# A change to a kernel

A Trainium2 kernel in raw Bass. Each change is traced through the code before it is run; then its result is given, and at the end why.

## The inputs

From the reference program:

~~~python
kernel_name = 'mk_pixart_seq_d4_seqx_r4_c07a1e'
~~~

The reference program's inputs, by name, type and shape:

~~~text
x: float32 [16, 256, 256]
cond_1024: float32 [16, 256]
ctx_1024: float32 [16, 120, 256]
L0_xcond_adaln_w: float32 [256, 1536]
L0_xcond_adaln_b: float32 [1536]
L0_xcond_qkv_w: float32 [256, 768]
L0_xcond_qkv_b: float32 [768]
L0_xcond_sa_proj_w: float32 [256, 256]
L0_xcond_sa_proj_b: float32 [256]
L0_xcond_q_w: float32 [256, 256]
L0_xcond_q_b: float32 [256]
L0_xcond_kv_w: float32 [256, 512]
L0_xcond_kv_b: float32 [512]
L0_xcond_ca_proj_w: float32 [256, 256]
L0_xcond_ca_proj_b: float32 [256]
L0_xcond_fc1_w: float32 [256, 1024]
L0_xcond_fc1_b: float32 [1024]
L0_xcond_fc2_w: float32 [1024, 256]
L0_xcond_fc2_b: float32 [256]
L1_xcond_Wq: float32 [256, 256]
L1_xcond_bq: float32 [256]
L1_xcond_Wkv: float32 [256, 512]
L1_xcond_bkv: float32 [512]
L1_xcond_Wp: float32 [256, 256]
L1_xcond_bp: float32 [256]
L1_xcond_Wss_q: float32 [256, 512]
L1_xcond_bss_q: float32 [512]
L1_xcond_Wss_kv: float32 [256, 512]
L1_xcond_bss_kv: float32 [512]
L2_xcond_ada_w: float32 [256, 1536]
L2_xcond_ada_b: float32 [1536]
L2_xcond_qkv_w: float32 [256, 768]
L2_xcond_qkv_b: float32 [768]
L2_xcond_self_o_w: float32 [256, 256]
L2_xcond_self_o_b: float32 [256]
L2_xcond_norm2_g: float32 [256]
L2_xcond_norm2_b: float32 [256]
L2_xcond_q_w: float32 [256, 256]
L2_xcond_q_b: float32 [256]
L2_xcond_kv_w: float32 [256, 512]
L2_xcond_kv_b: float32 [512]
L2_xcond_cross_o_w: float32 [256, 256]
L2_xcond_cross_o_b: float32 [256]
L2_xcond_mlp_w1: float32 [256, 1024]
L2_xcond_mlp_b1: float32 [1024]
L2_xcond_mlp_w2: float32 [1024, 256]
L2_xcond_mlp_b2: float32 [256]
L3_xcond_W_mod: float32 [256, 1536]
L3_xcond_b_mod: float32 [1536]
L3_xcond_W_qkv: float32 [256, 768]
L3_xcond_b_qkv: float32 [768]
L3_xcond_W_proj: float32 [256, 256]
L3_xcond_b_proj: float32 [256]
L3_xcond_W_qc: float32 [256, 256]
L3_xcond_b_qc: float32 [256]
L3_xcond_W_kvc: float32 [256, 512]
L3_xcond_b_kvc: float32 [512]
L3_xcond_W_cproj: float32 [256, 256]
L3_xcond_b_cproj: float32 [256]
L3_xcond_W_mlp1: float32 [256, 1024]
L3_xcond_b_mlp1: float32 [1024]
L3_xcond_W_mlp2: float32 [1024, 256]
L3_xcond_b_mlp2: float32 [256]
~~~

## The kernel

This version passes the check below. Parts that the changes do not touch are left out, as marked.

~~~python
from contextlib import ExitStack
import numpy as np
import concourse.bass as bass
from concourse import mybir
F32 = mybir.dt.float32
F32R = mybir.dt.float32r
ALU = mybir.AluOpType
ACT = mybir.ActivationFunctionType
AX = mybir.AxisListType
P = 128
D = 256
KC = D // P
H = 16
HD = D // H
NT = 256
TT = NT // P
S = 120
MLP = 4 * D
MC = MLP // P
QUAD = 4
SLOT = 1024
BANK = 512
SLOTS = 3
SCALE = HD ** -0.5
LO_ROW = 64
MAX_ROW = 96
STACK_ROWS = MAX_ROW + 2
FULL = (True, False, True, True)
EPS = (1e-6, 1e-5, 1e-6, 1e-6)
CTX_LN = (False, True, False, True)
LAYERS = 4
def head_of(j):
    return (j % 2) * (H // 2) + j // 2
OFF_PE = ("ld", "N", "NC", "ST")
CROSS_ATT = ["S0", "S1", "S2", "M0", "S3", "T0", "M1", "T1", "PV0", "T2", "PV1", "T3", "PV2", "PV3", "O1", "O2",
             "PR"]
L1_FIRST = ["C", "KV", "LN", "Q"]
def role_steps(layer, role):
    if FULL[layer]:
        words = [word.split(".") for word in BODY]
        return [step for r, step in words if r == role and step not in OFF_PE]
    return [] if role == "E" else L1_FIRST + CROSS_ATT
COST = {"LN": 0.4, "QK": 3.5, "V": 1.8, "C": 0.2, "KV": 2.0, "Q": 1.8, "S": 0.45, "M": 0.1, "T": 0.45,
        "PV": 0.55, "O1": 0.9, "O2": 0.4, "PR": 1.8, "H": 3.5, "F2": 7.0, "ld": 0.0, "ST": 0.0, "N": 0.0,
        "NC": 0.0}
def cost(step):
    return COST[step] if step in COST else COST[step.rstrip("01234567")]
def merge(a, b):
    total = [sum(cost(e[2]) for e in x) or 1 for x in (a, b)]
    at = [0.0, 0.0]
    out, i, j = [], 0, 0
    while i < len(a) or j < len(b):
        if j >= len(b) or (i < len(a) and at[0] / total[0] <= at[1] / total[1]):
            out.append(a[i])
            at[0] += cost(a[i][2])
            i += 1
        else:
            out.append(b[j])
            at[1] += cost(b[j][2])
            j += 1
    return out
BODY = """
E.ld E.N G.ld G.N G.NC
F.LN F.QK F.V G.C G.KV G.LN G.Q E.LN E.H0
F.S0 F.S1 E.H1 F.S2 F.S3 F.S4 F.M0 F.S5 E.F2 E.ST
F.T0 F.S6 F.T1 F.PV0 F.S7 F.T2 F.PV1 F.M1 G.S0 F.T3 F.PV2 G.S1 F.T4 F.PV3 F+.ld F+.N
G.S2 G.M0 F.T5 F.PV4 G.S3 F.T6 F.PV5 G.M1 F.T7 F.PV6 G.T0 F.PV7
F.O1 G.T1 G.PV0 F.O2 G.T2 G.PV1 F.PR G.T3 G.PV2 G.PV3 G.O1 G.O2 G.PR
""".split()
AHEAD = {"F+": 3, "F": 2, "G": 1, "E": 0}
def turn(layer, i, nb):
    out = []
    for word in BODY:
        role, step = word.split(".")
        if 0 <= i + AHEAD[role] < nb:
            out.append((role[0], layer, step, i + AHEAD[role]))
    return out
def entries(role, layer, steps, n):
    return [(role, layer, s, n) for s in steps]
def segments(nb):
    pairs = nb // 2
    out = [("pre", 0), ("weights", 0), ("mlp", 0)]
    def run(steps):
        out.append(("run", steps))
    def loop(count, steps):
        if count > 0:
            out.append(("loop", count, steps))
    for i in (-3, -2, -1, 0):
        run(turn(0, i, nb))
    loop(nb - 4, turn(0, 1, nb))
    run(turn(0, nb - 3, nb))
    first, second, early = L1_FIRST, CROSS_ATT + ["ST"], ["ld", "N", "NC"]
    def second_of(role, n):
        half = entries(role, 1, second, n)
        return half[:8] + entries(role, 1, early, n + 1) + half[8:] if n + 1 < pairs else half
    def pair(n):
        return merge(second_of("F", n), entries("G", 1, first, n)) + \
            merge(entries("F", 1, first, n + 1), second_of("G", n))
    out.append(("pre", 1))
    run(merge(turn(0, nb - 2, nb), entries("F", 1, early, 0)))
    run(merge(turn(0, nb - 1, nb), entries("F", 1, first, 0)) + entries("G", 1, early, 0))
    out.append(("weights", 2))
    out.append(("mlp", 2))
    run(pair(0))
    loop(pairs - 3, pair(1))
    if pairs > 2:
        run(pair(pairs - 2))
    run(merge(second_of("F", pairs - 1), entries("G", 1, first, pairs - 1)))
    out.append(("pre", 2))
    run(merge(second_of("G", pairs - 1), turn(2, -3, nb) + turn(2, -2, nb)))
    run(turn(2, -1, nb))
    loop(nb - 3, turn(2, 0, nb))
    run(turn(2, nb - 3, nb))
    out.append(("pre", 3))
    run(merge(turn(2, nb - 2, nb), turn(3, -3, nb) + turn(3, -2, nb)))
    out.append(("weights", 3))
    run(merge(turn(2, nb - 1, nb), turn(3, -1, nb)))
    out.append(("mlp", 3))
    loop(nb - 3, turn(3, 0, nb))
    for i in (nb - 3, nb - 2, nb - 1):
        run(turn(3, i, nb))
    return out
class Signal:
    def __init__(self, sem, steps, batches, by=1):
        self.sem, self.by = sem, by
        self.steps = [list(steps(layer)) for layer in range(LAYERS)]
        self.base = [0]
        for layer in range(LAYERS):
            self.base.append(self.base[-1] + by * len(self.steps[layer]) * batches[layer])
    def after(self, layer, step, n, nth=-1):
        at = [i for i, s in enumerate(self.steps[layer]) if s == step][nth]
        return n * (self.by * len(self.steps[layer])) + (self.base[layer] + self.by * (at + 1))
    def before(self, layer, n):
        if not self.steps[layer]:
            return self.base[layer]
        return n * (self.by * len(self.steps[layer])) + self.base[layer]
    def wait_before(self, eng, layer, n):
        value = self.before(layer, n)
        if not isinstance(value, int) or value > 0:
            eng.wait_ge(self.sem, value)
def numbered(name, steps):
    return [s for s in steps if s.startswith(name) and s[len(name):].isdigit()]
def places(steps):
    users = [e[:3] for e in steps if e[2] not in OFF_PE and not e[2].startswith("PV")]
    return {e: i % SLOTS for i, e in enumerate(users)}
def walk(eng, program, handler, at_pre=None, at_weights=None, at_mlp=None):
    for seg in program:
        if seg[0] == "pre":
            if at_pre:
                at_pre(seg[1])
        elif seg[0] == "weights":
            if at_weights:
                at_weights(seg[1])
        elif seg[0] == "mlp":
            if at_mlp:
                at_mlp(seg[1])
        elif seg[0] == "run":
            place = places(seg[1])
            for role, layer, step, n in seg[1]:
                handler(role, layer, step, n, False, place.get((role, layer, step)))
        elif seg[1] > 0:
            place = places(seg[2])
            with eng.Fori(0, seg[1]) as it:
                for role, layer, step, dn in seg[2]:
                    handler(role, layer, step, it + dn, True, place.get((role, layer, step)))
def build_program(nc, a, out, nb=16):
    program = segments(nb)
    ctx = ExitStack()
    with ctx:
        def sb(name, shape, dt=F32):
            return ctx.enter_context(nc.sbuf_tensor(name, shape, dt))
        def scratch(name, shape):
            return nc.dram_tensor(name, shape, F32, kind="Internal").ap()
# ... lines 174 to 184 left out
        w_cp = sb("w_cp", [P, KC, D])
        w_fc1 = sb("w_fc1", [P, KC, MLP])
        w_fc2 = sb("w_fc2", [P, MC, D])
# ... lines 188 to 201 left out
        x_stage = {"F": sb("x_stage", [P, TT, D]), "G": x["E"]}
# ... lines 203 to 215 left out
        gate_now = {r: sb(f"gate_now_{r}", [P, 2, D]) for r in "FE"}
        gated = {r: sb(f"gated_{r}", [P, TT, D]) for r in "FE"}
# ... lines 218 to 224 left out
        k_stack = {"F": sb("k_stack_F", [P, H * NT]), "G": sb("k_stack_G", [P, H * S])}
# ... lines 226 to 233 left out
        o_norm = {"F": sb("o_norm_F", [P, TT, D]), "G": x_hat["G"]}
        o_t = x_t
        h_t = sb("h_t", [P, MC, NT])
        bias_rows = probs["F"][0]
        gate_sb = probs["F"][1]
        slot = [ctx.enter_context(nc.psum_tensor(f"slot{i}", [P, SLOT], F32)) for i in range(SLOTS)]
        o_acc = {r: ctx.enter_context(nc.psum_tensor(f"o_acc_{r}", [P, BANK], F32)) for r in "FG"}
        def batches(role):
            return [(nb if FULL[m] else nb // 2) for m in range(LAYERS)]
        def signal(name, steps, by=1):
            made = {}
            for r in "FGE":
                used = any(steps(m, r) for m in range(LAYERS))
                made[r] = Signal(ctx.enter_context(nc.semaphore(f"{name}_{r}")) if used else None,
                                 lambda m, r=r: steps(m, r), batches(r), by)
            return made
        def only(*names):
            return lambda m, r: [s for s in role_steps(m, r) if s in names]
        def norms(m, r):
            if not FULL[m]:
                return [] if r == "E" else ["N", "NC"]
            return ["N", "NC"] if r == "G" and CTX_LN[m] else ["N"]
        def loads_x(m, r):
            return r == "F" or (r == "G" and not FULL[m])
        def out_banks(m, r):
            if r == "E":
                return []
            return ["PV3", "PV7"] if FULL[m] and r == "F" else ["PV1", "PV3"]
        psum_ready = signal("psum_ready", lambda m, r: role_steps(m, r))
# ... lines 263 to 279 left out
        max_parts_ready = signal("max_parts_ready", lambda m, r: numbered("M", role_steps(m, r)))
        r_den_ready = signal("r_den_ready", only("O1"))
        o_norm_ready = signal("o_norm_ready", only("O1"))
        gated_ready = signal("gated_ready", lambda m, r: {"F": ["PR"], "G": [], "E": ["F2"]}[r] if FULL[m] else [])
        x_cross_ready = signal("x_cross_ready", lambda m, r: ["PR"] if FULL[m] and r == "G" else [])
        rstd_ready = signal("rstd_ready", norms)
        x_biased = signal("x_biased", lambda m, r: [s for s in norms(m, r) if s == "N"])
        x_mid_ready = signal("x_mid_ready", lambda m, r: ["PR"] if FULL[m] and r == "F" else [])
        x_new_ready = signal("x_new_ready", lambda m, r: (["F2"] if r == "E" else []) if FULL[m] else
                             ([] if r == "E" else ["PR"]))
        x_loaded = signal("x_loaded", lambda m, r: ["ld"] if loads_x(m, r) else [], 16)
        gate_step = {"F": "LN", "E": "ld"}
        gate_loaded = signal("gate_loaded", lambda m, r: [gate_step[r]] if FULL[m] and r in gate_step else [], 16)
# ... lines 293 to 299 left out
        cond_loaded = ctx.enter_context(nc.semaphore("cond_loaded"))
        silu_step = ctx.enter_context(nc.semaphore("silu_step"))
        silu_exp = ctx.enter_context(nc.semaphore("silu_exp"))
        silu_psum = ctx.enter_context(nc.semaphore("silu_psum"))
        const_ready = ctx.enter_context(nc.semaphore("const_ready"))
        ident_zero = ctx.enter_context(nc.semaphore("ident_zero"))
        ident_ready = ctx.enter_context(nc.semaphore("ident_ready"))
        rows_loaded = ctx.enter_context(nc.semaphore("rows_loaded"))
        ada_loaded = ctx.enter_context(nc.semaphore("ada_loaded"))
        bias_spread = ctx.enter_context(nc.semaphore("bias_spread"))
        gate_bias_loaded = ctx.enter_context(nc.semaphore("gate_bias_loaded"))
        wf_loaded = ctx.enter_context(nc.semaphore("wf_loaded"))
        wg_loaded = ctx.enter_context(nc.semaphore("wg_loaded"))
        we_loaded = ctx.enter_context(nc.semaphore("we_loaded"))
        pre_psum = ctx.enter_context(nc.semaphore("pre_psum"))
        cols_ready = ctx.enter_context(nc.semaphore("cols_ready"))
        mods_ready = ctx.enter_context(nc.semaphore("mods_ready"))
        gate_ready = ctx.enter_context(nc.semaphore("gate_ready"))
        gate_times_bias = ctx.enter_context(nc.semaphore("gate_times_bias"))
        gate_stored = ctx.enter_context(nc.semaphore("gate_stored"))
        CONSTS = 1 + 3 + 2 * 5
        def name(m, full_names, l1):
            return a[{0: f"L0_xcond_{full_names[0]}", 2: f"L2_xcond_{full_names[1]}",
                      3: f"L3_xcond_{full_names[2]}"}[m] if m != 1 else f"L1_xcond_{l1}"]
        def w(m, key):
            table = {
                "ada_w": ("adaln_w", "ada_w", "W_mod"), "ada_b": ("adaln_b", "ada_b", "b_mod"),
                "qkv_w": ("qkv_w", "qkv_w", "W_qkv"), "qkv_b": ("qkv_b", "qkv_b", "b_qkv"),
                "proj_w": ("sa_proj_w", "self_o_w", "W_proj"), "proj_b": ("sa_proj_b", "self_o_b", "b_proj"),
                "q_w": ("q_w", "q_w", "W_qc"), "q_b": ("q_b", "q_b", "b_qc"),
                "kv_w": ("kv_w", "kv_w", "W_kvc"), "kv_b": ("kv_b", "kv_b", "b_kvc"),
                "cp_w": ("ca_proj_w", "cross_o_w", "W_cproj"), "cp_b": ("ca_proj_b", "cross_o_b", "b_cproj"),
                "fc1_w": ("fc1_w", "mlp_w1", "W_mlp1"), "fc1_b": ("fc1_b", "mlp_b1", "b_mlp1"),
                "fc2_w": ("fc2_w", "mlp_w2", "W_mlp2"), "fc2_b": ("fc2_b", "mlp_b2", "b_mlp2"),
            }
            return name(m, table[key], None)
        l1 = {k: a[f"L1_xcond_{k}"] for k in ("Wq", "bq", "Wkv", "bkv", "Wp", "bp", "Wss_q", "bss_q", "Wss_kv",
                                              "bss_kv")}
        COL = {"ada": 0, "qkv": 12, "q": 18, "kv": 20, "fc1": 24, "gamma": 32, "beta": 34}
        COL1 = {"ada": 0, "q": 8, "kv": 10}
        def row_vectors(m):
            if not FULL[m]:
                return [(0, l1["bss_q"]), (4, l1["bss_kv"]), (COL1["q"], l1["bq"]), (COL1["kv"], l1["bkv"])]
            v = [(COL["ada"], w(m, "ada_b")), (COL["qkv"], w(m, "qkv_b")), (COL["q"], w(m, "q_b")),
                 (COL["kv"], w(m, "kv_b")), (COL["fc1"], w(m, "fc1_b"))]
            if m == 2:
                v += [(COL["gamma"], a["L2_xcond_norm2_g"]), (COL["beta"], a["L2_xcond_norm2_b"])]
            return v
        def n_rows(m):
            return max(at + v.shape[0] // P for at, v in row_vectors(m))
        def col(m, key, i):
            at = (COL if FULL[m] else COL1)[key] + i
            return cols[m % 2][:, at:at + 1]
        def mod_sources(m):
            starts = (256, 0, 1024, 768) if FULL[m] else (0, 256, 512, 768)
            return [s + P * c for s in starts for c in range(KC)]
        def rows_done(m):
            return 16 * sum(len(row_vectors(i)) for i in range(m + 1))
        ADA_DMAS = [1, 2, 1, 1]
        def ada_done(m):
            return 16 * sum(ADA_DMAS[:m + 1])
        SPREAD = [3, 2, 3, 3]
        def spread_done(m):
            return 16 * sum(SPREAD[:m + 1])
        WF_DMAS = [2, 3, 2, 2]
        def wf_done(m):
            return 16 * sum(WF_DMAS[:m + 1])
        PRE_PSUM = [3, 2, 3, 3]
        def pre_done(m, k):
            return sum(PRE_PSUM[:m]) + k
        FULL_BEFORE = [sum(FULL[:m]) for m in range(LAYERS + 1)]
        def stack_source(dram, part, width):
            return dram.rearrange("(h d) e w -> e d h w", d=HD)[part]
        def hat_of(r, m):
            return x_hat["E" if r == "G" and not FULL[m] else r]
        def is_self(m, r):
            return FULL[m] and r == "F"
        def parts_of(r, m, step, here):
            for c in range(KC):
                if step == "QK":
                    yield slot[here][:, c * NT:(c + 1) * NT], col(m, "qkv", c), q_parts[r], c
                    yield slot[here][:, BANK + c * NT:BANK + (c + 1) * NT], col(m, "qkv", KC + c), k_parts, c
                elif step == "Q":
                    yield slot[here][:, c * NT:(c + 1) * NT], col(m, "q", c), q_parts[r], c
                else:
                    yield slot[here][:, c * S:(c + 1) * S], col(m, "kv", c), kc_parts[r], c
        block = ctx.enter_context(nc.Block())
        @block.sync
        def _(sp):
            def weight(dst, src, sem, chunks=KC):
                sp.dma_start(dst, src.rearrange("(k p) n -> p k n", k=chunks)).then_inc(sem, 16)
            def load_ada(m):
                if FULL[m]:
                    weight(w_ada[:, :, :], w(m, "ada_w"), ada_loaded)
                else:
                    weight(w_ada[:, :, 0:2 * D], l1["Wss_q"], ada_loaded)
                    weight(w_ada[:, :, 2 * D:4 * D], l1["Wss_kv"], ada_loaded)
            def pre(m):
# ... lines 398 to 409 left out
                        sp.wait_ge(psum_ready["F"].sem, psum_ready["F"].after(m - 1, prev, last))
# ... lines 411 to 414 left out
                if m > 0:
                    if FULL[m - 1]:
                        sp.wait_ge(psum_ready["F"].sem, psum_ready["F"].after(m - 1, "V", nb - 1))
                    else:
                        for r in "FG":
                            sp.wait_ge(psum_ready[r].sem, psum_ready[r].after(m - 1, "Q", nb // 2 - 1))
                if FULL[m]:
                    weight(w_qkv[:, :, :], w(m, "qkv_w"), wf_loaded)
# ... lines 423 to 430 left out
                for tile, v in spread:
                    sp.dma_start(tile[m % 2][:, :], v.unsqueeze(0).to_broadcast([P, D])).then_inc(bias_spread, 16)
                if FULL[m]:
                    sp.wait_ge(gate_times_bias, FULL_BEFORE[m] + 1)
# ... lines 435 to 438 left out
            def weights_g(m):
                if m > 0:
                    prev = 0 if m == 2 else m - 1
                    sp.wait_ge(psum_ready["G"].sem, psum_ready["G"].after(prev, "PR", nb - 1))
                weight(w_kv2[:, :, :], w(m, "kv_w"), wg_loaded)
                weight(w_q2[:, :, :], w(m, "q_w"), wg_loaded)
                weight(w_cp[:, :, :], w(m, "cp_w"), wg_loaded)
            def weights_e(m):
                if m > 0:
                    prev = 0 if m == 2 else m - 1
                    sp.wait_ge(psum_ready["E"].sem, psum_ready["E"].after(prev, "F2", nb - 1))
                weight(w_fc1[:, :, :], w(m, "fc1_w"), we_loaded)
                weight(w_fc2[:, :, :], w(m, "fc2_w"), we_loaded, MC)
            def batch(r, m, n):
                return n if FULL[m] else 2 * n + (r == "G")
            def handler(r, m, step, n, looping, here):
                b = batch(r, m, n)
                if FULL[m] and step == gate_step.get(r):
                    g = 0 if r == "F" else 2
                    gate_src = gate_rows[m][bass.ds(b, 1), g:g + 2, :].to_broadcast([P, 2, D])
                    (x_mid_ready if r == "F" else x_new_ready)[r].wait_before(sp, m, n)
                    sp.wait_ge(gate_stored, 16 * (FULL_BEFORE[m] + 1))
                    sp.dma_start(gate_now[r][:, :, :], gate_src).then_inc(gate_loaded[r].sem, 16)
                if step == "ld":
                    if loads_x(m, r):
                        x_src = x_in[m][bass.ds(b, 1)].rearrange("o (t p) d -> p (o t) d", p=P)
                        x_biased[r].wait_before(sp, m, n)
                        if r == "G":
                            x_new_ready["E"].wait_before(sp, m, 0)
                        if m > 0:
                            if looping:
# ... lines 470 to 513 left out
                        .then_inc(max_row_loaded[h][r].sem, 16)
                elif step == "ST":
                    b = batch(r, m, n)
                    after = "F2" if FULL[m] else "PR"
                    dst = x_out[m][bass.ds(b, 1)].rearrange("o (t p) d -> p (o t) d", p=P)
                    sp.wait_ge(x_new_ready[r].sem, x_new_ready[r].after(m, after, n))
                    sp.dma_start(dst, x_new[r][:, :, :]).then_inc(x_stored[r].sem, 16)
            walk(sp, program, handler, pre, weights_g, weights_e)
# ... lines 522 to 524 left out
        def _(pool):
            nc.gpsimd.memset(ident[:, :], 0.0).then_inc(ident_zero, 1)
            pool.wait_ge(ident_zero, 1)
            nc.gpsimd.affine_select(out=ident[:, :], in_=ident[:, :], compare_op=ALU.not_equal, fill=1.0, base=0,
                                    pattern=[[-1, P]], channel_multiplier=1).then_inc(ident_ready, 1)
# ... lines 530 to 542 left out
            def rstd_of(r, m, step, n):
                pool.wait_ge(var_ready[r].sem, var_ready[r].after(m, step, n))
                if step == "NC":
                    nc.gpsimd.tensor_tensor(c_rstd[r][0:S, :], c_var_eps[r][0:S, :], minus_half[0:S, 0:1], ALU.pow)\
                        .then_inc(rstd_ready[r].sem, 1)
                else:
                    nc.gpsimd.tensor_tensor(rstd[r][:, :], var_eps[r][:, :], minus_half[:, :], ALU.pow)\
                        .then_inc(rstd_ready[r].sem, 1)
            def pre_add(r, m, n):
                pool.wait_ge(x_hat_ready[r].sem, x_hat_ready[r].after(m, "N", n))
# ... lines 553 to 561 left out
                if FULL[m] and r != "G":
                    pool.wait_ge(gate_loaded[r].sem, gate_loaded[r].after(m, gate_step[r], n))
                    bias = gate_now[r][:, 1:2, :].to_broadcast([P, TT, D])
                else:
                    pool.wait_ge(bias_spread, spread_done(m))
                    bias = cp_bias[m % 2][:, :].unsqueeze(1).to_broadcast([P, TT, D])
                nc.gpsimd.tensor_tensor(x[r][:, :, :], src[:, :, :], bias, ALU.add).then_inc(x_biased[r].sem, 1)
            def handler(r, m, step, n, looping, here):
                if step == "N" or (step == "NC" and CTX_LN[m]):
                    rstd_of(r, m, step, n)
                if step == ("LN" if loads_x(m, r) else "N"):
                    pre_add(r, m, n)
                if step == "PR" and FULL[m] and r == "F":
                    pool.wait_ge(gated_ready[r].sem, gated_ready[r].after(m, "PR", n))
                    pool.wait_ge(x_biased[r].sem, x_biased[r].after(m, "N", n))
                    x_biased["G"].wait_before(pool, m, n)
                    if not looping:
                        x_stored["F"].wait_before(pool, m, 0)
                    nc.gpsimd.tensor_tensor(x_mid[:, :, :], x["F"][:, :, :], gated["F"][:, :, :], ALU.add)\
                        .then_inc(x_mid_ready[r].sem, 1)
                elif step == "F2":
                    pool.wait_ge(gated_ready[r].sem, gated_ready[r].after(m, "F2", n))
                    pool.wait_ge(x_biased[r].sem, x_biased[r].after(m, "N", n))
                    x_stored[r].wait_before(pool, m, n)
                    if not looping:
                        x_stored["G"].wait_before(pool, m, 0)
                    nc.gpsimd.tensor_tensor(x_new["E"][:, :, :], x["E"][:, :, :], gated["E"][:, :, :], ALU.add)\
                        .then_inc(x_new_ready[r].sem, 1)
            walk(pool, program, handler)
        @block.vector
        def _(dve):
            def pre(m):
                if m == 0:
                    dve.wait_ge(silu_exp, 1)
                    nc.vector.tensor_scalar(cond_e[:, :], cond_e[:, :], 1.0, None, ALU.add).then_inc(silu_step, 1)
                    dve.wait_ge(silu_step, 1)
                    nc.vector.reciprocal(cond_e[:, :], cond_e[:, :]).then_inc(silu_step, 1)
                    dve.wait_ge(silu_step, 2)
                    nc.vector.tensor_tensor(cond[:, :], cond[:, :], cond_e[:, :], ALU.mult).then_inc(silu_step, 1)
                    dve.wait_ge(silu_psum, 1)
                    nc.vector.tensor_copy(silu_t[:, :, :].rearrange("p k b -> p (k b)"), o_acc["F"][:, 0:KC * nb])\
                        .then_inc(silu_step, 1)
                dve.wait_ge(pre_psum, pre_done(m, 1))
                nc.vector.tensor_copy(cols[m % 2][:, 0:n_rows(m)], o_acc["F"][:, 0:n_rows(m)])\
# ... lines 606 to 610 left out
                    last = nc.vector.tensor_scalar(mods[m % 2][:, :, j], o_acc["F"][:, 64 + nb * j:64 + nb * (j + 1)],
                                                   col(m, "ada", src // P), one, ALU.add, ALU.add)
# ... lines 613 to 617 left out
                        last = nc.vector.tensor_tensor(gate_sb[0:nb, 2 * g, :], o_acc["F"][0:nb, g * D:(g + 1) * D],
                                                       bias_rows[0:nb, 2 * g, :], ALU.add)
# ... lines 620 to 627 left out
                    dve.wait_ge(context_loaded[r].sem, context_loaded[r].after(m, "ld", n))
# ... lines 629 to 636 left out
                        dve.wait_ge(x_cross_ready["G"].sem, x_cross_ready["G"].after(m, "PR", n))
                    elif FULL[m] and r == "G":
                        dve.wait_ge(x_mid_ready["F"].sem, x_mid_ready["F"].after(m, "PR", n))
                    else:
                        dve.wait_ge(x_loaded[r].sem, x_loaded[r].after(m, "ld", n))
# ... lines 642 to 655 left out
            def low_parts(r, m, step, n, here):
                dve.wait_ge(hi_ready[r].sem, hi_ready[r].after(m, step, n))
                for src, bias, tile, c in parts_of(r, m, step, here):
                    last = nc.vector.scalar_tensor_tensor(out=tile[:, 1, c, :].bitcast(F32R), in0=src, scalar=bias,
                                                          in1=tile[:, 0, c, :], op0=ALU.add, op1=ALU.subtract)
                last.then_inc(lo_ready[r].sem, 1)
            def handler(r, m, step, n, looping, here):
# ... lines 663 to 729 left out
                elif step == "PR":
                    dve.wait_ge(psum_ready[r].sem, psum_ready[r].after(m, step, n))
                    src = slot[here][:, 0:TT * D].rearrange("p (t d) -> p t d", t=TT)
                    if FULL[m] and r == "F":
                        dve.wait_ge(gate_loaded[r].sem, gate_loaded[r].after(m, gate_step[r], n))
                        nc.vector.tensor_tensor(gated[r][:, :, :], src, gate_now[r][:, 0:1, :].to_broadcast([P, TT, D]),
                                                ALU.mult).then_inc(gated_ready[r].sem, 1)
                    else:
                        dve.wait_ge(x_biased[r].sem, x_biased[r].after(m, "N", n))
# ... lines 739 to 741 left out
                        else:
                            x_stored[r].wait_before(dve, m, n)
                            x_biased["G"].wait_before(dve, m, 0)
                            x_stored["E"].wait_before(dve, m, 0)
                            nc.vector.tensor_tensor(x_new[r][:, :, :], src, x[r][:, :, :], ALU.add)\
                                .then_inc(x_new_ready[r].sem, 1)
                elif step == "F2":
                    dve.wait_ge(psum_ready[r].sem, psum_ready[r].after(m, step, n))
                    dve.wait_ge(gate_loaded[r].sem, gate_loaded[r].after(m, gate_step[r], n))
                    x_new_ready[r].wait_before(dve, m, n)
                    nc.vector.tensor_tensor(gated[r][:, :, :],
                                            slot[here][:, 0:TT * D].rearrange("p (t d) -> p t d", t=TT),
                                            gate_now[r][:, 0:1, :].to_broadcast([P, TT, D]), ALU.mult)\
                        .then_inc(gated_ready[r].sem, 1)
            walk(dve, program, handler, pre)
        @block.scalar
        def _(act):
            def pre(m):
                if m == 0:
                    act.wait_ge(cond_loaded, 16)
                    nc.scalar.activation(cond_e[:, :], cond[:, :], ACT.Exp, scale=-1.0).then_inc(silu_exp, 1)
            def handler(r, m, step, n, looping, here):
                if here is not None:
                    ps = slot[here]
                if step == "LN":
                    act.wait_ge(psum_ready[r].sem, psum_ready[r].after(m, step, n))
                    plain = FULL[m] and r == "G"
                    if not plain:
                        act.wait_ge(mod_ready[r].sem, mod_ready[r].after(m, "ld", n))
                    elif m == 2 and not looping:
                        act.wait_ge(cols_ready, m + 1)
# ... lines 773 to 790 left out
                        act.wait_ge(mod_ready[r].sem, mod_ready[r].after(m, "ld", n))
# ... lines 792 to 839 left out
        def _(pe):
            mm = nc.tensor.matmul
            def transpose(dst, src, rows_in):
                return nc.tensor.transpose(dst, src, ident[0:rows_in, 0:rows_in])
            def release(r, m, step, n=None, before=False):
# ... lines 845 to 861 left out
                    s = o_t_ready
                elif step[0] == "H":
                    s = h_ready
                elif step == "F2" or (step == "PR" and is_self(m, r)):
                    s = gated_ready
                else:
                    s = x_cross_ready if FULL[m] else x_new_ready
# ... lines 869 to 872 left out
            last_user = {}
            def pre(m):
                pre_bank = o_acc["F"]
                if m == 0:
# ... lines 877 to 884 left out
                    pe.wait_ge(o_raw_ready["F"].sem,
                               o_raw_ready["F"].after(m - 1, end, (nb if FULL[m - 1] else nb // 2) - 1))
# ... lines 887 to 899 left out
                            last = mm(pre_bank[0:nb, g * D:(g + 1) * D], silu_t[:, k, :],
                                      w_ada[:, k, at:at + D], start=k == 0, stop=k == KC - 1)
                    last.then_inc(pre_psum, 1)
            def weights_wait(r, m, looping):
                if looping:
                    return
                if r == "F" or not FULL[m]:
                    pe.wait_ge(wf_loaded, wf_done(m))
                else:
                    sem, dmas = (we_loaded, 2) if r == "E" else (wg_loaded, 3)
                    pe.wait_ge(sem, 16 * dmas * (FULL_BEFORE[m] + 1))
            def handler(r, m, step, n, looping, here):
                if step in OFF_PE:
# ... lines 913 to 923 left out
                    pe.wait_ge(x_hat_ready[r].sem, x_hat_ready[r].after(m, "N", n))
# ... lines 925 to 928 left out
                elif step == "C":
                    if CTX_LN[m]:
                        pe.wait_ge(x_hat_ready[r].sem, x_hat_ready[r].after(m, "NC", n))
                    else:
                        pe.wait_ge(context_loaded[r].sem, context_loaded[r].after(m, "ld", n))
                    src = (context_hat if CTX_LN[m] else context)[r]
                    for k in range(KC):
                        last = transpose(ps[:, k * S:(k + 1) * S], src[0:S, k * P:(k + 1) * P], S)
                elif step in ("QK", "Q"):
                    weights_wait(r, m, looping)
                    pe.wait_ge(x_t_ready[r].sem, x_t_ready[r].after(m, "LN", n))
                    weight = w_q2 if FULL[m] and r == "G" else w_qkv
                    for c in range(4 if step == "QK" else 2):
# ... lines 942 to 947 left out
                            last = mm(ps[:, t * D:(t + 1) * D], x_t[r][:, k, t * P:(t + 1) * P],
                                      w_qkv[:, k, 2 * D:3 * D], start=k == 0, stop=k == KC - 1)
                elif step == "KV":
                    weights_wait(r, m, looping)
                    pe.wait_ge(context_t_ready[r].sem, context_t_ready[r].after(m, "C", n))
                    weight, at = (w_kv2, 0) if FULL[m] else (w_qkv, D)
                    for c in range(KC):
# ... lines 955 to 1017 left out
                elif step == "O2":
                    pe.wait_ge(o_norm_ready[r].sem, o_norm_ready[r].after(m, "O1", n))
                    for k in range(KC):
                        for t in range(TT):
                            last = transpose(ps[:, k * NT + t * P:k * NT + (t + 1) * P],
                                             o_norm[r][:, t, k * P:(k + 1) * P], P)
                elif step == "PR":
                    pe.wait_ge(o_t_ready[r].sem, o_t_ready[r].after(m, "O2", n))
                    weight = w_cp if FULL[m] and r == "G" else w_proj[m % 2]
                    for t in range(TT):
                        for k in range(KC):
                            last = mm(ps[:, t * D:(t + 1) * D], o_t[r][:, k, t * P:(t + 1) * P], weight[:, k, :],
                                      start=k == 0, stop=k == KC - 1)
                elif step[0] == "H":
                    pe.wait_ge(x_t_ready[r].sem, x_t_ready[r].after(m, "LN", n))
                    weights_wait(r, m, looping)
                    for i in range(4):
                        c = 4 * int(step[1:]) + i
                        for k in range(KC):
                            last = mm(ps[:, i * NT:(i + 1) * NT], w_fc1[:, k, c * P:(c + 1) * P], x_t[r][:, k, :],
                                      start=k == 0, stop=k == KC - 1)
                elif step == "F2":
                    pe.wait_ge(h_ready[r].sem, h_ready[r].after(m, "H1", n))
                    for t in range(TT):
                        for k in range(MC):
                            last = mm(ps[:, t * D:(t + 1) * D], h_t[:, k, t * P:(t + 1) * P], w_fc2[:, k, :],
                                      start=k == 0, stop=k == MC - 1)
                last.then_inc(psum_ready[r].sem, 1)
            loop_last, loop_dn = {}, {}
            for seg in program:
# ... lines 1048 to 1066 left out
_OUTS = [((16, 256, 256), 'float32')]
def kernel(**inputs):
# ... lines 1069 to 1074 left out
    for name, value in inputs.items():
        a = _np.ascontiguousarray(value)
        arrays[f"in_{name}_dram"] = a
        aps[name] = nc.dram_tensor(f"in_{name}_dram", a.shape, _mybir.dt.from_np(a.dtype), kind="ExternalInput").ap()
    out = nc.dram_tensor("out_0_dram", _OUTS[0][0], _mybir.dt.from_np(_np.dtype(_OUTS[0][1])),
# ... lines 1080 to 1084 left out
~~~

## The check

Each version is built for the chip and then run in the instruction-level simulator with its race detector on. The run must end, and the outputs must be finite and agree with the reference within bounds. A version can fail by a data race, a semaphore race, a deadlock, NaN or inf, wrong values, a read of memory that it has not written, or a refusal by the build. The simulator fills memory that was never written with NaN and refuses most reads of bytes that still belong to an earlier tile.

## Change 1, to the kernel above

~~~diff
--- before.py
+++ after.py
@@ -32,16 +32,13 @@
 def head_of(j):
     return (j % 2) * (H // 2) + j // 2
 OFF_PE = ("ld", "N", "NC", "ST")
-CROSS_ATT = ["S0", "S1", "S2", "M0", "S3", "T0", "M1", "T1", "PV0", "T2", "PV1", "T3", "PV2", "PV3", "O1", "O2",
-             "PR"]
-L1_FIRST = ["C", "KV", "LN", "Q"]
 def role_steps(layer, role):
-    if FULL[layer]:
-        words = [word.split(".") for word in BODY]
-        return [step for r, step in words if r == role and step not in OFF_PE]
-    return [] if role == "E" else L1_FIRST + CROSS_ATT
+    if not FULL[layer]:
+        return [] if role == "E" else [w[2:] for who in "YX" for w in HALF if w[0] == who]
+    words = [word.split(".") for word in BODY]
+    return [step for who in (role + "+", role) for r, step in words if r == who and step not in OFF_PE]
 COST = {"LN": 0.4, "QK": 3.5, "V": 1.8, "C": 0.2, "KV": 2.0, "Q": 1.8, "S": 0.45, "M": 0.1, "T": 0.45,
-        "PV": 0.55, "O1": 0.9, "O2": 0.4, "PR": 1.8, "H": 3.5, "F2": 7.0, "ld": 0.0, "ST": 0.0, "N": 0.0,
+        "PV": 0.55, "O1": 0.9, "O2": 0.4, "PR": 1.8, "H": 3.5, "F20": 3.5, "F21": 3.5, "ld": 0.0, "ST": 0.0, "N": 0.0,
         "NC": 0.0}
 def cost(step):
     return COST[step] if step in COST else COST[step.rstrip("01234567")]
@@ -60,14 +57,17 @@
             j += 1
     return out
 BODY = """
-E.ld E.N G.ld G.N G.NC
-F.LN F.QK F.V G.C G.KV G.LN G.Q E.LN E.H0
-F.S0 F.S1 E.H1 F.S2 F.S3 F.S4 F.M0 F.S5 E.F2 E.ST
-F.T0 F.S6 F.T1 F.PV0 F.S7 F.T2 F.PV1 F.M1 G.S0 F.T3 F.PV2 G.S1 F.T4 F.PV3 F+.ld F+.N
-G.S2 G.M0 F.T5 F.PV4 G.S3 F.T6 F.PV5 G.M1 F.T7 F.PV6 G.T0 F.PV7
-F.O1 G.T1 G.PV0 F.O2 G.T2 G.PV1 F.PR G.T3 G.PV2 G.PV3 G.O1 G.O2 G.PR
+F.S0 G.T0 F.S1 G.T1 G.PV0 F.S2 G.T2 G.PV1 F.S3 G.T3 G.PV2 F.S4 G.PV3 F.M0 F.S5 F.S6 G.O1 F.T0 F.S7 G.O2
+F.T1 F.PV0 F.T2 G.PR F.PV1 F.M1
+E.ld E.N G+.ld G+.NC G+.N F.T3 F.PV2 G+.C F.T4 F.PV3 G+.KV F+.ld F+.N F.T5 F.PV4 E.LN G+.LN F.T6 F.PV5 F.T7
+E.H0 F.PV6 F.PV7 G+.Q F.O1 E.H1 F.O2 E.F20 F.PR
+F+.LN G+.S0 F+.QK G+.S1 F+.V G+.S2 E.F21 E.ST G+.M0 G+.S3 G+.M1
 """.split()
-AHEAD = {"F+": 3, "F": 2, "G": 1, "E": 0}
+AHEAD = {"F+": 3, "F": 2, "G+": 1, "G": 0, "E": 0}
+HALF = """
+Y.C Y.LN X.M0 X.M1 Y.Q Y.KV X.T0 X.T1 X.PV0 X.T2 X.PV1 X.T3 X.PV2 X.PV3 Y.S0 X.O1 Y.S1 X.O2 Y.S2 X.PR Y.S3
+""".split()
+EARLY_AT = 9
 def turn(layer, i, nb):
     out = []
     for word in BODY:
@@ -79,45 +79,55 @@
     return [(role, layer, s, n) for s in steps]
 def segments(nb):
     pairs = nb // 2
-    out = [("pre", 0), ("weights", 0), ("mlp", 0)]
+    out = []
     def run(steps):
         out.append(("run", steps))
     def loop(count, steps):
         if count > 0:
             out.append(("loop", count, steps))
-    for i in (-3, -2, -1, 0):
+    def full_turns(layer):
+        run(turn(layer, 0, nb))
+        loop(nb - 4, turn(layer, 1, nb))
+        run(turn(layer, nb - 3, nb))
+    def early(role, n):
+        return entries(role, 1, ("ld", "N", "NC"), n)
+    def half(x, xn, y, yn):
+        steps = []
+        for at, word in enumerate(HALF):
+            if at == EARLY_AT and xn is not None and xn + 1 < pairs:
+                steps += early(x, xn + 1)
+            who, n = (x, xn) if word[0] == "X" else (y, yn)
+            if n is not None and n < pairs:
+                steps.append((who, 1, word[2:], n))
+        return steps + ([(x, 1, "ST", xn)] if xn is not None else [])
+    out += [("pre", 0), ("weights", 0), ("mlp", 0)]
+    for i in (-3, -2, -1):
         run(turn(0, i, nb))
-    loop(nb - 4, turn(0, 1, nb))
-    run(turn(0, nb - 3, nb))
-    first, second, early = L1_FIRST, CROSS_ATT + ["ST"], ["ld", "N", "NC"]
-    def second_of(role, n):
-        half = entries(role, 1, second, n)
-        return half[:8] + entries(role, 1, early, n + 1) + half[8:] if n + 1 < pairs else half
-    def pair(n):
-        return merge(second_of("F", n), entries("G", 1, first, n)) + \
-            merge(entries("F", 1, first, n + 1), second_of("G", n))
+    full_turns(0)
     out.append(("pre", 1))
-    run(merge(turn(0, nb - 2, nb), entries("F", 1, early, 0)))
-    run(merge(turn(0, nb - 1, nb), entries("F", 1, first, 0)) + entries("G", 1, early, 0))
+    run(merge(turn(0, nb - 2, nb), early("F", 0)))
+    run(merge(turn(0, nb - 1, nb), half(None, None, "F", 0)) + early("G", 0))
     out.append(("weights", 2))
     out.append(("mlp", 2))
-    run(pair(0))
-    loop(pairs - 3, pair(1))
+    run(half("F", 0, "G", 0) + half("G", 0, "F", 1))
+    loop(pairs - 3, half("F", 1, "G", 1) + half("G", 1, "F", 2))
     if pairs > 2:
-        run(pair(pairs - 2))
-    run(merge(second_of("F", pairs - 1), entries("G", 1, first, pairs - 1)))
+        run(half("F", pairs - 2, "G", pairs - 2) + half("G", pairs - 2, "F", pairs - 1))
+    run(half("F", pairs - 1, "G", pairs - 1))
     out.append(("pre", 2))
-    run(merge(second_of("G", pairs - 1), turn(2, -3, nb) + turn(2, -2, nb)))
+    run(merge(half("G", pairs - 1, None, None), turn(2, -3, nb) + turn(2, -2, nb)))
     run(turn(2, -1, nb))
-    loop(nb - 3, turn(2, 0, nb))
-    run(turn(2, nb - 3, nb))
+    full_turns(2)
     out.append(("pre", 3))
     run(merge(turn(2, nb - 2, nb), turn(3, -3, nb) + turn(3, -2, nb)))
     out.append(("weights", 3))
-    run(merge(turn(2, nb - 1, nb), turn(3, -1, nb)))
+    old, new = turn(2, nb - 1, nb), turn(3, -1, nb)
+    i = [e[2] for e in old].index("N") + 1
+    j = [(e[0], e[2]) for e in new].index(("G", "ld"))
+    run(merge(old[:i], new[:j]) + merge(old[i:], new[j:]))
     out.append(("mlp", 3))
-    loop(nb - 3, turn(3, 0, nb))
-    for i in (nb - 3, nb - 2, nb - 1):
+    full_turns(3)
+    for i in (nb - 2, nb - 1):
         run(turn(3, i, nb))
     return out
 class Signal:
@@ -280,12 +290,12 @@
         max_parts_ready = signal("max_parts_ready", lambda m, r: numbered("M", role_steps(m, r)))
         r_den_ready = signal("r_den_ready", only("O1"))
         o_norm_ready = signal("o_norm_ready", only("O1"))
-        gated_ready = signal("gated_ready", lambda m, r: {"F": ["PR"], "G": [], "E": ["F2"]}[r] if FULL[m] else [])
+        gated_ready = signal("gated_ready", lambda m, r: {"F": ["PR"], "G": [], "E": ["F20", "F21"]}[r] if FULL[m] else [])
         x_cross_ready = signal("x_cross_ready", lambda m, r: ["PR"] if FULL[m] and r == "G" else [])
         rstd_ready = signal("rstd_ready", norms)
         x_biased = signal("x_biased", lambda m, r: [s for s in norms(m, r) if s == "N"])
         x_mid_ready = signal("x_mid_ready", lambda m, r: ["PR"] if FULL[m] and r == "F" else [])
-        x_new_ready = signal("x_new_ready", lambda m, r: (["F2"] if r == "E" else []) if FULL[m] else
+        x_new_ready = signal("x_new_ready", lambda m, r: (["F21"] if r == "E" else []) if FULL[m] else
                              ([] if r == "E" else ["PR"]))
         x_loaded = signal("x_loaded", lambda m, r: ["ld"] if loads_x(m, r) else [], 16)
         gate_step = {"F": "LN", "E": "ld"}
@@ -439,14 +449,15 @@
             def weights_g(m):
                 if m > 0:
                     prev = 0 if m == 2 else m - 1
-                    sp.wait_ge(psum_ready["G"].sem, psum_ready["G"].after(prev, "PR", nb - 1))
+                    sp.wait_ge(psum_ready["G"].sem, psum_ready["G"].after(prev, "Q", nb - 1))
                 weight(w_kv2[:, :, :], w(m, "kv_w"), wg_loaded)
                 weight(w_q2[:, :, :], w(m, "q_w"), wg_loaded)
-                weight(w_cp[:, :, :], w(m, "cp_w"), wg_loaded)
             def weights_e(m):
                 if m > 0:
                     prev = 0 if m == 2 else m - 1
-                    sp.wait_ge(psum_ready["E"].sem, psum_ready["E"].after(prev, "F2", nb - 1))
+                    sp.wait_ge(psum_ready["G"].sem, psum_ready["G"].after(prev, "PR", nb - 1))
+                    sp.wait_ge(psum_ready["E"].sem, psum_ready["E"].after(prev, "F21", nb - 1))
+                weight(w_cp[:, :, :], w(m, "cp_w"), we_loaded)
                 weight(w_fc1[:, :, :], w(m, "fc1_w"), we_loaded)
                 weight(w_fc2[:, :, :], w(m, "fc2_w"), we_loaded, MC)
             def batch(r, m, n):
@@ -514,7 +525,7 @@
                         .then_inc(max_row_loaded[h][r].sem, 16)
                 elif step == "ST":
                     b = batch(r, m, n)
-                    after = "F2" if FULL[m] else "PR"
+                    after = "F21" if FULL[m] else "PR"
                     dst = x_out[m][bass.ds(b, 1)].rearrange("o (t p) d -> p (o t) d", p=P)
                     sp.wait_ge(x_new_ready[r].sem, x_new_ready[r].after(m, after, n))
                     sp.dma_start(dst, x_new[r][:, :, :]).then_inc(x_stored[r].sem, 16)
@@ -579,8 +590,8 @@
                         x_stored["F"].wait_before(pool, m, 0)
                     nc.gpsimd.tensor_tensor(x_mid[:, :, :], x["F"][:, :, :], gated["F"][:, :, :], ALU.add)\
                         .then_inc(x_mid_ready[r].sem, 1)
-                elif step == "F2":
-                    pool.wait_ge(gated_ready[r].sem, gated_ready[r].after(m, "F2", n))
+                elif step == "F21":
+                    pool.wait_ge(gated_ready[r].sem, gated_ready[r].after(m, "F21", n))
                     pool.wait_ge(x_biased[r].sem, x_biased[r].after(m, "N", n))
                     x_stored[r].wait_before(pool, m, n)
                     if not looping:
@@ -745,13 +756,13 @@
                             x_stored["E"].wait_before(dve, m, 0)
                             nc.vector.tensor_tensor(x_new[r][:, :, :], src, x[r][:, :, :], ALU.add)\
                                 .then_inc(x_new_ready[r].sem, 1)
-                elif step == "F2":
+                elif step in ("F20", "F21"):
+                    t = int(step[2])
                     dve.wait_ge(psum_ready[r].sem, psum_ready[r].after(m, step, n))
-                    dve.wait_ge(gate_loaded[r].sem, gate_loaded[r].after(m, gate_step[r], n))
-                    x_new_ready[r].wait_before(dve, m, n)
-                    nc.vector.tensor_tensor(gated[r][:, :, :],
-                                            slot[here][:, 0:TT * D].rearrange("p (t d) -> p t d", t=TT),
-                                            gate_now[r][:, 0:1, :].to_broadcast([P, TT, D]), ALU.mult)\
+                    if t == 0:
+                        dve.wait_ge(gate_loaded[r].sem, gate_loaded[r].after(m, gate_step[r], n))
+                        x_new_ready[r].wait_before(dve, m, n)
+                    nc.vector.tensor_tensor(gated[r][:, t, :], slot[here][:, 0:D], gate_now[r][:, 0, :], ALU.mult)\
                         .then_inc(gated_ready[r].sem, 1)
             walk(dve, program, handler, pre)
         @block.scalar
@@ -862,7 +873,7 @@
                     s = o_t_ready
                 elif step[0] == "H":
                     s = h_ready
-                elif step == "F2" or (step == "PR" and is_self(m, r)):
+                elif step[:2] == "F2" or (step == "PR" and is_self(m, r)):
                     s = gated_ready
                 else:
                     s = x_cross_ready if FULL[m] else x_new_ready
@@ -900,13 +911,13 @@
                             last = mm(pre_bank[0:nb, g * D:(g + 1) * D], silu_t[:, k, :],
                                       w_ada[:, k, at:at + D], start=k == 0, stop=k == KC - 1)
                     last.then_inc(pre_psum, 1)
-            def weights_wait(r, m, looping):
+            def weights_wait(r, m, step, looping):
                 if looping:
                     return
                 if r == "F" or not FULL[m]:
                     pe.wait_ge(wf_loaded, wf_done(m))
                 else:
-                    sem, dmas = (we_loaded, 2) if r == "E" else (wg_loaded, 3)
+                    sem, dmas = (we_loaded, 3) if r == "E" or step == "PR" else (wg_loaded, 2)
                     pe.wait_ge(sem, 16 * dmas * (FULL_BEFORE[m] + 1))
             def handler(r, m, step, n, looping, here):
                 if step in OFF_PE:
@@ -935,7 +946,7 @@
                     for k in range(KC):
                         last = transpose(ps[:, k * S:(k + 1) * S], src[0:S, k * P:(k + 1) * P], S)
                 elif step in ("QK", "Q"):
-                    weights_wait(r, m, looping)
+                    weights_wait(r, m, step, looping)
                     pe.wait_ge(x_t_ready[r].sem, x_t_ready[r].after(m, "LN", n))
                     weight = w_q2 if FULL[m] and r == "G" else w_qkv
                     for c in range(4 if step == "QK" else 2):
@@ -948,7 +959,7 @@
                             last = mm(ps[:, t * D:(t + 1) * D], x_t[r][:, k, t * P:(t + 1) * P],
                                       w_qkv[:, k, 2 * D:3 * D], start=k == 0, stop=k == KC - 1)
                 elif step == "KV":
-                    weights_wait(r, m, looping)
+                    weights_wait(r, m, step, looping)
                     pe.wait_ge(context_t_ready[r].sem, context_t_ready[r].after(m, "C", n))
                     weight, at = (w_kv2, 0) if FULL[m] else (w_qkv, D)
                     for c in range(KC):
@@ -1023,6 +1034,7 @@
                                              o_norm[r][:, t, k * P:(k + 1) * P], P)
                 elif step == "PR":
                     pe.wait_ge(o_t_ready[r].sem, o_t_ready[r].after(m, "O2", n))
+                    weights_wait(r, m, step, looping)
                     weight = w_cp if FULL[m] and r == "G" else w_proj[m % 2]
                     for t in range(TT):
                         for k in range(KC):
@@ -1030,18 +1042,18 @@
                                       start=k == 0, stop=k == KC - 1)
                 elif step[0] == "H":
                     pe.wait_ge(x_t_ready[r].sem, x_t_ready[r].after(m, "LN", n))
-                    weights_wait(r, m, looping)
+                    weights_wait(r, m, step, looping)
                     for i in range(4):
                         c = 4 * int(step[1:]) + i
                         for k in range(KC):
                             last = mm(ps[:, i * NT:(i + 1) * NT], w_fc1[:, k, c * P:(c + 1) * P], x_t[r][:, k, :],
                                       start=k == 0, stop=k == KC - 1)
-                elif step == "F2":
+                elif step in ("F20", "F21"):
+                    t = int(step[2])
                     pe.wait_ge(h_ready[r].sem, h_ready[r].after(m, "H1", n))
-                    for t in range(TT):
-                        for k in range(MC):
-                            last = mm(ps[:, t * D:(t + 1) * D], h_t[:, k, t * P:(t + 1) * P], w_fc2[:, k, :],
-                                      start=k == 0, stop=k == MC - 1)
+                    for k in range(MC):
+                        last = mm(ps[:, 0:D], h_t[:, k, t * P:(t + 1) * P], w_fc2[:, k, :],
+                                  start=k == 0, stop=k == MC - 1)
                 last.then_inc(psum_ready[r].sem, 1)
             loop_last, loop_dn = {}, {}
             for seg in program:
~~~

### Trace

1. Hunks in diff order.
- `role_steps`, `BODY`, `AHEAD`, `HALF`: new step order per role. G is split into `G+` (ahead 1) and `G` (ahead 0), and `F2` becomes `F20`/`F21`. This shifts Signal counts built on `role_steps`, such as those of `psum_ready`, and the `slot` places.
- `COST`: entries for F20 and F21.
- `segments`: new run/loop lists, `full_turns`, `half`, and a split merge of layers 2 and 3.
- `gated_ready` E now has two steps; `x_new_ready` E is on F21.
- `weights_g`/`weights_e`: `w_cp` moves to `we_loaded` (3 DMAs), and `wg_loaded` drops to 2.
- SP `ST`, Pool F21, DVE F20/F21, PE release, `weights_wait` with a step, PE F20/F21: renames and half-size pieces.

2. Role order in full layers. `for who in (role + "+", role)` gives G: C, KV, LN, Q, S0, S1, S2, M0, S3, M1, then T0, T1, PV0 and so on. In BODY, G+ at turn i is batch i+1, and the G words of turn i+1 belong to the same batch. Issue order on PE is G words of batch i, then G+ words of batch i+1, so C to M1 of a batch precede its T0. Counts and order agree for `psum_ready["G"]`. F gives LN, QK, V, S0 to PR, with F+ at i+3 and F at i+2; also consistent. M0 and M1 have no place in doubt: `numbered("M", ...)` keeps their order.

3. F20/F21. PE writes `ps[:, 0:D]`, 256 fp32 = 1 KiB, within one bank, K-chunks 0 to 7 with `start=k == 0`. DVE reads `slot[here][:, 0:D]` and writes `gated[r][:, t, :]`, t = 0, 1, shape [128, 256] on all three operands, one PSUM input. F20 waits `x_new_ready[r].wait_before(dve, m, n)`, so Pool has finished reading `gated` of n-1; F21 follows in DVE order and writes the other half. Pool waits `after(m, "F21", n)`, the count 2n+2 above the base, so both halves are complete. ACT's reuse of `h_t` lies in left-out lines, so it is not judged.

4. Weights. `wg_loaded` gets 2 DMAs = 32 per full layer and KV/Q wait 32·(FULL_BEFORE+1). `we_loaded` gets 3 = 48, and H and G.PR wait 48·(FULL_BEFORE+1). For `w_cp`, `weights_e` waits for G's PR of `prev`, batch 15. For `w_kv2`/`w_q2`, the wait is on G's Q of batch 15; KV precedes Q in BODY, and matmuls complete in program order as the Trainium skill's TensorE page states. These are sound.

5. Does layer 1's order break the `w_qkv` reload? HALF has `Y.Q Y.KV`, while `pre(2)` waits for `after(m - 1, "Q", nb // 2 - 1)`, and KV also reads `w_qkv`. Q alone would not cover the last KV. But SP's walk meets the `ST` of F, n=7, at the end of `half("F", 7, "G", 7)`, before `pre(2)`. There it waits `x_new_ready[r].after(m, after, n)`, which follows F.PR of n=7. In HALF, Y.KV of G comes before X.PR, so PE finished that KV first. The suspicion closes on the ST wait.

6. Reused buffers in full turns. `o_t = x_t`: F.O2 and F.PR of i+2 come before F+.LN of i+3. `o_norm["G"]` is `x_hat["G"]`: G.O1/O2 of batch i come before G+.N of i+1. `x_mid`: Pool at F.PR i+2 waits `x_biased["G"].wait_before(pool, m, n)`, i.e. G batches up to i+1, whose G+.N stands earlier in the same turn. No inversion appears here.

7. Now the order `G+.ld G+.NC G+.N`; earlier it was `G.ld G.N G.NC`. `norms` is untouched: `return ["N", "NC"] if r == "G" and CTX_LN[m] else ["N"]`. It governs `rstd_ready = signal("rstd_ready", norms)`. Which layers are touched? FULL with CTX_LN true is only layer 3. In layers 0 and 2 the list is ["N"] and the NC handler on Pool does nothing. Layer 1 still uses `("ld", "N", "NC")`. So layers 0 to 2 are unaffected.

8. Layer 3, G, n=0, in `turn(3, -1)` (G+ with -1+1 = 0). With base B, `after(3, "N", 0)` = B+1 and `after(3, "NC", 0)` = B+2. Every engine walks the same list, so NC is handled first. Pool at NC runs `pool.wait_ge(var_ready[r].sem, var_ready[r].after(m, step, n))`. The definition of `var_ready` is left out, but it is indexed by the same N and NC names. On the `norms` order, NC needs the second increment, while DVE at NC supplies only the first. Pool then stops at B+2 with B+1 present.

9. Can DVE go on to N and supply the second increment? DVE's `norm` is partly left out. The pieces printed are its source waits (`context_loaded`, `x_mid_ready`). The normalised result, `x_hat_ready`, must come after `rstd`. If DVE applies rstd within the NC step, it waits `rstd_ready.after(3, "NC", 0)` = B+2. Pool must execute both pow instructions to reach that, and the second needs the variance DVE computes at N, after this wait. This holds from the printed `rstd_ready` alone: even if Pool passes NC, it raises rstd only to B+1, and DVE still needs B+2. DVE and Pool wait on each other for ever.

10. Were the apply step on another engine, the meanings would still be swapped. NC's increment would meet a wait for N (B+1), releasing a reader of `rstd["G"]` before its pow if that reader had not first waited for NC. That would be a wrong ordering rather than a stop. The printed ACT handler opens at `LN`, with no N branch before it, which suits DVE doing the apply.

11. Does the split merge avoid it? `new[:j]` stops before ("G","ld"), and `merge(old[i:], new[j:])` keeps the relative order ld, NC, N. Layer 2's list has no N/NC pair for G on that semaphore. The inversion survives, and the layer-3 loop repeats it.

12. Weighing: slots, weights, F20/F21 and the layer-1 reload hold on the printed lines. The certain fault is NC issued before N against counts that place N first, met at layer 3, batch 0. The likeliest consequence is Pool and DVE stopped on var/rstd counts; a wrong ordering is the alternative if left-out lines place the apply elsewhere. The forecast is a hang in layer 3.

Verdict before the run: it deadlocks (chance of passing: 6 in 100).

### Result

The version deadlocked.

~~~text
DeadlockException: Deadlock detected!
simulate(): machine quiescent with 24 timeline(s) still parked — deadlock:
  core 0 I-1048: parked on SemWait { wait: SyncWait { sync_type: semaphore, id: 135, ant_name: Some("lo_ready_G"), wait_mode: sem_ge_imm, wait_value: Some(81), wait_reg: None }, receive_overhead_ns: 0 }
  core 0 I-12373: parked on SemWait { wait: SyncWait { sync_type: semaphore, id: 132, ant_name: Some("x_hat_ready_G"), wait_mode: sem_ge_imm, wait_value: Some(50), wait_reg: None }, receive_overhead_ns: 29 }
  core 0 I-1808: parked on SemWait { wait: SyncWait { sync_type: semaphore, id: 129, ant_name: Some("var_ready_G"), wait_mode: sem_ge_imm, wait_value: Some(50), wait_reg: None }, receive_overhead_ns: 35 }
  core 0 I-4212: parked on SemWait { wait: SyncWait { sync_type: semaphore, id: 123, ant_name: Some("stats_ready_G"), wait_mode: sem_ge_imm, wait_value: Some(50), wait_reg: None }, receive_overhead_ns: 7 }
[cut]
~~~

## Trying a fix

Steps 7 and 8 found it. `stats_ready_G`, `var_ready_G` and `x_hat_ready_G` all wait for 50: base 16+16+16 = 48, plus 2 for NC. The likely self-wait on stats precedes step 9's cycle. Restoring `G+.N G+.NC` matches `norms` and layer 1, keeping any left-out buffer guards in their passing order.

~~~diff
--- before.py
+++ after.py
@@ -60,5 +60,5 @@
 F.S0 G.T0 F.S1 G.T1 G.PV0 F.S2 G.T2 G.PV1 F.S3 G.T3 G.PV2 F.S4 G.PV3 F.M0 F.S5 F.S6 G.O1 F.T0 F.S7 G.O2
 F.T1 F.PV0 F.T2 G.PR F.PV1 F.M1
-E.ld E.N G+.ld G+.NC G+.N F.T3 F.PV2 G+.C F.T4 F.PV3 G+.KV F+.ld F+.N F.T5 F.PV4 E.LN G+.LN F.T6 F.PV5 F.T7
+E.ld E.N G+.ld G+.N G+.NC F.T3 F.PV2 G+.C F.T4 F.PV3 G+.KV F+.ld F+.N F.T5 F.PV4 E.LN G+.LN F.T6 F.PV5 F.T7
 E.H0 F.PV6 F.PV7 G+.Q F.O1 E.H1 F.O2 E.F20 F.PR
 F+.LN G+.S0 F+.QK G+.S1 F+.V G+.S2 E.F21 E.ST G+.M0 G+.S3 G+.M1
~~~

N now raises each count to 49 and NC to 50, for batch 0 and every later one. N needs F.PR of its own batch, which stands one turn earlier, and C still follows NC, so the swap closes no new cycle. PE order, slot places and the layer 2 to 3 split stay as they are. The remaining risk is a fault later in layer 3 that the stop hid, such as a missing guard in left-out lines. Chance of passing: 83 in 100.

The patched version passed the check.

The run confirms that the swap ends the stop and that no second fault shows; the patched version was not run on a chip. It cures the fault and gives up only NC ahead of N. "for batch 0 and every later one" is wrong: 49 and 50 belong to batch 0, and each later batch adds two. The self-wait and the buffer guards are guesses at left-out lines. Reversing the `norms` list for layer 3 is another place, untried.

## Why change 1 failed

The deciding rule comes from the code: `after` turns a step's place in the signal's list into a count, so steps must be issued in list order. Before the change, `G.ld G.N G.NC` agreed with `norms` and protected these waits. The same unsatisfiable waits would hang a chip (not run); the Trainium skill's page on hangs names them as a usual cause.

The trace in hindsight. Steps 7 and 8 decided it: the swapped pair against the list in `norms`, and a wait for B+2. The result puts the stop earlier than the account given: a `stats_ready_G` wait for the NC value is parked too. Step 8's "DVE at NC supplies only the first", with Pool stopping "with B+1 present", is thus unproven; `var_ready_G` likely still held B. Step 9's mutual wait of Pool and DVE over `rstd_ready` is not among the uncut lines; its claim to hold "from the printed `rstd_ready` alone" rested on a guess about the left-out `norm`. Step 10's guess about who applies rstd was not tested; the wrong ordering it offered instead, which step 12 calls a semaphore race, was not reported. Step 12's "var/rstd counts" likewise misses the parked `stats_ready_G` wait. Steps 4 to 6 recount correctly, and the pass of the patched version agrees with them. No second fault was named, and none showed.

To carry over. When a step list that drives engines is reordered, check every signal whose list is written separately from it, here `norms`: its step order must match the new issue order in each layer that uses both steps.
